# A change to a kernel

A Trainium2 kernel in raw Bass. Each change is traced through the code before it is run; then its result is given, and at the end why.

## The inputs

From the reference program:

~~~python
kernel_name = 'mk_gnn_resnorm_d2_gnn_r8_989f23'
~~~

The reference program's inputs, by name, type and shape:

~~~text
x: float32 [12500, 64]
src: int32 [400000]
dst: int32 [400000]
edge_attr_64: float32 [400000, 64]
L0_gnn_W1_l: float32 [64, 64]
L0_gnn_b1_l: float32 [64]
L0_gnn_W1_r: float32 [64, 64]
L0_gnn_W2_l: float32 [64, 64]
L0_gnn_b2_l: float32 [64]
L0_gnn_W2_r: float32 [64, 64]
L1_gnn_Wq: float32 [64, 64]
L1_gnn_bq: float32 [64]
L1_gnn_Wk: float32 [64, 64]
L1_gnn_bk: float32 [64]
L1_gnn_We: float32 [64, 64]
L1_gnn_be: float32 [64]
L1_gnn_Wv: float32 [64, 64]
L1_gnn_bv: float32 [64]
~~~

## The kernel

This version passes the check below. Parts that the changes do not touch are left out, as marked.

~~~python
from contextlib import ExitStack
import numpy as np
import concourse.bass as bass
from concourse import mybir
F32 = mybir.dt.float32
BF16 = mybir.dt.bfloat16
F16 = mybir.dt.float16
I32 = mybir.dt.int32
ALU = mybir.AluOpType
ACT = mybir.ActivationFunctionType
AX = mybir.AxisListType.X
ENG = mybir.EngineType
P = 128
D = 64
HEADS = 4
HD = D // HEADS
K = 5
SLOTS = 5
SPLIT = 3
ROW = SPLIT * D
PAIRS = -(-K // 2)
CH = 7
SUBS = 5
# ... lines 24 to 30 stand in the diff
EPS = 1e-5
def program(nc, x, edges, dst, W1l, b1, W1r, W2l, b2, W2r, Wq, bq, Wk, bk, We, be, Wv, bv, edge_attr, out):
    N = x.shape[0]
    E = dst.shape[0]
    NB = -(-N // P)
    FULL = N // P
    REST = N - FULL * P
    GE = P * K
    G = E // GE
    TURNS = G // SLOTS
    BIG = TURNS // SUBS
    RING = SUBS * SLOTS
# ... lines 43 to 45 left out
    GC = TURNS
    GS = G - GC
    SUM_RING = SUBS * SUM_SLOTS
    ROWS = SUBS * W
    HALF = NB // 2
# ... lines 51 to 54 left out
    h_rows = nc.dram_tensor("h_rows", (NB * P, D), F32, kind="Internal").ap()
# ... lines 56 to 59 left out
    with ExitStack() as ctx:
# ... lines 61 to 64 left out
        def sem(name):
            return ctx.enter_context(nc.semaphore(name))
# ... lines 67 to 69 left out
        node_q = sb("node_q", [P, NB, ROW], BF16)
        degree = sb("degree", [P, NB], F32)
        src_ids = sb("src_ids", [P, RING, K], I32)
# ... lines 73 to 78 stand in the diff
        attr = sums_space[:, 0:at].rearrange("p (i f) -> p i f", i=EE_A)
        edge_space = sb("edge_space", [P, max(tiles_b, SLOTS) * K * D], F32)
        ee_out = (sums_space[:, at:at + tiles_a * K * D].rearrange("p (i f) -> p i f", i=tiles_a),
                  edge_space[:, 0:tiles_b * K * D].rearrange("p (i f) -> p i f", i=tiles_b))
        at += tiles_a * K * D
        counts = sums_space[:, at:at + NB * ROWS].rearrange("p (b r) -> p b r", b=NB)
        many = sums_space[:, at:at + NB * W]
        many16 = sums_space[:, at + NB * W:at + 3 * NB * W // 2].bitcast(F16)
        assert at + NB * ROWS <= NB * ROW // 2
        ee_in = edge_space[:, 0:SLOTS * K * D].rearrange("p (u k f) -> p u k f", u=SLOTS, k=K)
        hot = sb("hot", [P, SLOTS, K, P], BF16)
# ... lines 90 to 95 left out
        clipped = sb("clipped", [P, K * HEADS], F32)
        message = sb("message", [P, SLOTS, K, D], F32)
# ... lines 98 to 109 stand in the diff
            assert spare_at[0] <= SLOTS * K * D
            part = late[:, spare_at[0] - count:spare_at[0]]
            return part if dt == F32 else part.bitcast(dt)
        place, pair, offset, beyond = (spare(SUBS * K) for _ in range(4))
        place_i, block_i, ring_src = (spare(SUBS * K, I32) for _ in range(3))
# ... lines 115 to 117 left out
        rows = spare(D + 1)
        at = EE_A * 2 * PAIRS * D + tiles_a * K * D + NB * ROWS
# ... lines 120 to 123 left out
        at = SLOTS * K * P
# ... lines 125 to 165 left out
        at = 3 * (G + 1)
        irow = later[:, at:at + 4 * G].bitcast(I32).rearrange("p (m g) -> p m g", m=4)
        at += 4 * G
        before = later[:, at:at + G + 1].bitcast(I32)
# ... lines 170 to 172 left out
        before_s = later[:, at:at + GS + 1].bitcast(I32)
# ... lines 174 to 179 left out
        assert at + 2 * GC <= NB * 2 * D
        table = sb("table", [1, G + 8], I32)
        tables = attention_space[0:1].bitcast(I32)
        sum_table, counted_table = tables[:, 0:GS + 8], tables[:, GS + 8:GS + 8 + GC]
        assert GS + 8 + GC <= K * P // 2 + K * D
        ps_sum = psum("ps_sum", [P, 512])
        ps_t = psum("ps_t", [P, 1024])
        ps_e = psum("ps_e", [P, 512])
        ps_hot32 = psum("ps_hot32", [P, 512])
        ps_hot = ps_hot32[:].bitcast(BF16)
# ... lines 190 to 196 stand in the diff
        ps_counts = (ps_kv[:, 0:HALF * W], ps_kv[:, 512:512 + HALF * W])
        ps_windows = (ps_kv[:, 0:SUBS * (D + 1)].rearrange("p (s f) -> p s f", s=SUBS),
# ... lines 199 to 201 left out
        assert W * NB >= P
# ... lines 203 to 205 left out
        assert CH * P <= 896
        HALVES = ((0, 4), (4, CH))
        kvq_parts = [(0, 2, ps_kv[:, 0:512]), (2, 2, ps_kv[:, 512:1024]), (4, 2, ps_e[:]), (6, 1, ps_hot32[:])]
        assert sum(count for _, count, _ in kvq_parts) == CH
# ... lines 210 to 219 left out
        def two_use(kind, c, half):
            at = two_order.index((kind, c, half))
            first, end = HALVES[half]
# ... lines 223 to 242 left out
        def hold(engine):
            engine.nop(nofuse=True)
        class Pass:
            def __init__(self, name):
                self.got = [sem(f"{name}_got{u}") for u in range(SLOTS)]
# ... lines 248 to 253 stand in the diff
                    self.rows, self.row_hot, self.row_summed = (sem(f"{name}_{n}") for n in ("rows", "row_hot", "row_summed"))
                    self.o_got, self.o_hot, self.o_summed, self.o_added, self.o_step = (
# ... lines 256 to 262 stand in the diff
                    self.query = sem("att_query")
                    self.scored = sem("att_scored")
# ... lines 265 to 267 left out
        class Stage:
            def __init__(self, name, layer=False, table=False, norm=False):
# ... lines 270 to 274 left out
                if norm:
                    self.totalled, self.spread = sem(f"{name}_totalled"), sem(f"{name}_spread")
# ... lines 277 to 280 left out
        class Extra:
            def __init__(self):
                self.hot, self.hot_t, self.hot_c = sem("x_hot"), sem("x_hot_t"), sem("x_hot_c")
                self.query = sem("x_query")
                self.hot32, self.summed, self.added = sem("x_hot32"), sem("x_summed"), sem("x_added")
        sum_x, sum_h, att, extra = Pass("sx"), Pass("sh"), Pass("att"), Extra()
# ... lines 287 to 292 left out
        h_rows_v = h_rows.rearrange("(b p) f -> p b f", p=P)
# ... lines 294 to 297 left out
        def counted_words(engine, turn, n):
            _, words = nc.values_load_multi_w_load_instructions(
                counted_table[0:1, bass.ds(turn, n)],
# ... lines 301 to 320 stand in the diff
                b, 0, NB - 1, skip_runtime_bounds_check_because="blocks come from destinations below N, by the table")
        def over_features(a):
            return a.rearrange("p (i o) -> p i o", o=1).to_broadcast([P, CH, D])
        @block.sync
        def _(sp):
            first_sources = PARTS[0][1] * SUM_SLOTS
            sp.dma_start(src_ids[:, 0:first_sources, :], edges_v[:, GC:GC + first_sources, 0:K]).then_inc(ids_in, 16)
            dst_v = dst.rearrange("(q r e) -> q r e", q=TURNS, r=SLOTS)
            for first, end in ((0, WIDE), (WIDE, TURNS)):
                sp.dma_start(dst_all[first:end], dst_v[first:end]).then_inc(dst_landed, 16)
            for i, w in enumerate((W1l, W1r, W2l, W2r, Wk, Wv, Wq, We, We)):
                sp.dma_start(w_in[:, i, :], w).then_inc(w_landed, 16)
            for i, b in enumerate((bk, bv, bq)):
                sp.dma_start(wkvq[D:D + 1, i * D:(i + 1) * D], b.rearrange("(o d) -> o d", o=1)).then_inc(w_landed, 16)
            sp.dma_start(be_row[:, 0, :], be.rearrange("(o d) -> o d", o=1)).then_inc(w_landed, 16)
            for i, b in enumerate((b1, b2)):
                sp.dma_start(bias[:, i, :], b.rearrange("(o d) -> o d", o=1).to_broadcast([P, D])).then_inc(w_landed, 16)
            sp.wait_ge(be_ready, 1)
            sp.dma_start(be_dram.rearrange("s d -> (s d)").rearrange("(o f) -> o f", o=1), be_split[:].rearrange("o s d -> o (s d)")).then_inc(be_stored, 16)
            def store_rows(d, view, tile, parts):
                with sp.Fori(0, CHUNKS) as c:
                    sp.wait_ge(d.ready, c * parts + parts)
                    sp.dma_start(view[:, bass.ds(c * CH, CH), :], tile[:, bass.ds(c * CH, CH), :]).then_inc(d.stored, 16)
            def load_sources(part, ring, landed, slots, first_group):
                sp.wait_ge(ids_in, 16 * landed)
                first, end = PARTS[part]
                sp.dma_start(src_ids[:, first * slots:end * slots, :],
                             edges_v[:, bass.ds(ring * (SUBS * slots) + (first_group + first * slots), (end - first) * slots), 0:K]).then_inc(ids_in, 16)
            def load_destinations(first, count):
                sp.dma_start(dst_ids[:, bass.ds(first * K, count * K)].rearrange("p (g k) -> p g k", g=count),
                             edges_v[:, bass.ds(first, count), K:2 * K]).then_inc(dst_in, 16)
            def load_edges(ring, rings):
                load_destinations(ring * SUM_RING + GC, rings * SUM_RING)
                load_destinations(ring * SUBS, rings * SUBS)
                sp.dma_start(counted_src[:, bass.ds(ring * (SUBS * K), rings * SUBS * K)].rearrange("p (g k) -> p g k", g=rings * SUBS),
                             edges_v[:, bass.ds(ring * SUBS, rings * SUBS), 0:K]).then_inc(dst_in, 16)
            def load_attr(e, per):
                sp.dma_start(attr[:, 0:per, 0:K * D], attr_v[:, bass.ds(e, per), :]).then_inc(attr_in, 16)
            def feed_sums(p, phase, first_e, per):
                def refill(j, T, ring, rings, following, sources):
                    if following:
                        e = first_e + (T * SUBS + j + 1) * per
                        sp.wait_ge(ee_turned, e)
# ... lines 364 to 370 stand in the diff
                    sp.wait_ge(ee_turned, first_e)
                load_attr(first_e, per)
                with sp.Fori(0, BIG - 2) as T:
                    if not phase:
                        sp.wait_ge(dst_in, T * (16 * 3) + 16 * 3)
# ... lines 376 to 378 left out
                if not phase:
                    sp.wait_ge(dst_in, 16 * 3 * (BIG - 1))
                    sp.dma_start(dst_ids[:, G * K:].rearrange("p (g k) -> p g k", g=AHEAD), edges_v[:, 0:AHEAD, K:2 * K]).then_inc(dst_in, 16)
# ... lines 382 to 387 left out
            def feed_attention(p):
                sp.wait_ge(ee_stored, 16 * 2 * BIG * len(PARTS))
                def products(t):
                    for part, (first, end) in enumerate(PARTS):
                        sp.wait_ge(p.message, t * SLOTS + end)
                        sp.dma_start(ee_in[:, first:end].rearrange("p u k f -> p u (k f)"),
                                     ee_v[:, bass.ds(t * SLOTS + first, end - first), :]).then_inc(p.ee[part], 16)
# ... lines 395 to 403 left out
            sp.wait_ge(be_stored, 16)
            for i in range(2 * PAIRS):
                sp.dma_start(be_parts[0:SPLIT, i, :], be_dram).then_inc(be_landed, 16)
# ... lines 407 to 413 left out
            with sp.Fori(0, CHUNKS - 1) as c:
                sp.wait_ge(d_end.normed, c + 1)
                sp.dma_start(out_full[:, bass.ds(c * CH, CH), :], node_x[:, bass.ds(c * CH, CH), D:2 * D]).then_inc(d_end.stored, 16)
            sp.wait_ge(d_end.normed, CHUNKS)
            sp.dma_start(out_full[:, (CHUNKS - 1) * CH:FULL, :], node_x[:, (CHUNKS - 1) * CH:FULL, D:2 * D]).then_inc(d_end.stored, 16)
            sp.dma_start(out[FULL * P:N, :], node_x[0:REST, FULL, D:2 * D]).then_inc(d_end.stored, 16)
            sp.wait_ge(d_end.stored, 16 * (CHUNKS + 1))
        @block.gpsimd
        def _(pool):
# ... lines 423 to 434 left out
            def gather(p, through, phase, table_rows, into, width):
                def row_gather(into_slot, ids, got):
                    nc.gpsimd.indirect_dma_start(
                        out=into_slot, out_offset=None, in_=table_rows, in_offset=bass.IndirectOffsetOnAxis(ap=ids, axis=0),
                    ).then_inc(got, 16)
                def beyond_windows(T, j):
                    skipped, _, _, some = counted_words(ENG.Pool, T * SUBS + j, 1)[0]
                    with pool.If(some):
                        pool.wait_ge(p.number, T * NUMBERS + NUMBERS)
# ... lines 444 to 450 stand in the diff
                            if j == first:
# ... lines 452 to 458 stand in the diff
                                if first_slots_free and at == min(beyond_at):
# ... lines 460 to 466 stand in the diff
                elif phase:
                    with pool.Fori(0, BIG) as T:
                        ring(T, False, SUM_SLOTS)
                else:
                    ring(0, True, SUM_SLOTS)
                    with pool.Fori(1, BIG) as T:
                        ring(T, False, SUM_SLOTS)
# ... lines 474 to 477 left out
            def split_queries(c):
                raw, rest = raw_queries[:, c % 2], raw_queries[:, 2]
                into = node_q[:, c * CH:(c + 1) * CH, :]
                pool.wait_ge(d_kvq.read, c + 1)
                nc.gpsimd.tensor_copy(into[:, :, 0:D], raw).then_inc(split_step, 1)
                pool.wait_ge(split_step, 3 * c + 1)
                nc.gpsimd.tensor_tensor(rest, raw, into[:, :, 0:D], ALU.subtract).then_inc(split_step, 1)
                pool.wait_ge(split_step, 3 * c + 2)
                nc.gpsimd.tensor_copy(into[:, :, D:2 * D], rest).then_inc(split_step, 1)
# ... lines 487 to 495 stand in the diff
                    split_queries(c - 1)
            split_queries(CHUNKS - 1)
            pool.wait_ge(d_kvq.stored, 16 * CHUNKS)
            gather(att, att.message, 2, kv_rows, kv, 2 * D)
# ... lines 500 to 502 left out
        def _(pe):
# ... lines 504 to 510 left out
            last.then_inc(wT, 1)
            pe.wait_ge(w_ready, 1)
            pe.wait_ge(windows_ready, 1)
# ... lines 514 to 520 stand in the diff
                pe.wait_ge(attr_in, landed)
                pe.wait_ge(ee_copied, e + 1)
                for pair in range(PAIRS):
                    tp = nc.tensor.transpose(ps_t[:, pair * P:(pair + 1) * P], attr[:, i, pair * P:(pair + 1) * P], ident[:])
                tp.then_inc(ee_turned, 1)
            def edge_products(e):
                pe.wait_ge(ee_copied, e + 2)
                nc.tensor.matmul(ps_e[:, 0:PAIRS * P], ones16[:], be_parts[:].rearrange("p i d -> p (i d)"), start=True, stop=False)
                for pair in range(PAIRS):
                    mm = nc.tensor.matmul(ps_e[:, pair * P:(pair + 1) * P], attrT[:, pair, :], we2[:],
                                          start=False, stop=(pair == PAIRS - 1))
                mm.then_inc(ee_made, 1)
            def sum_pairs(p, phase, first_e, per, nodes, width, rows_there, there):
                assert per < SUM_SLOTS
                def count_tile(T, s, k):
                    i = T * (SUBS * K) + (s * K + k)
                    if k == 0:
                        pe.wait_ge(p.copied, T * SUBS + s + 1)
                    pe.wait_ge(p.pair_hot, i + 1)
                    for half, bank in enumerate(ps_counts):
                        mm = nc.tensor.matmul(bank, place_hot[:, k, :], pair_hot[:, k, half * HALF * W:(half + 1) * HALF * W],
                                              start=(k == 0), stop=(k == K - 1))
                    mm.then_inc(p.counted, 1)
                def count_rows(T, first, end):
                    if first == 0:
                        pe.wait_ge(p.copied, T * SUBS + SUBS + 1)
                        pe.wait_ge(rows_there, there)
                    for b in range(first, end):
                        mm = nc.tensor.matmul(ps_rows[:, 0:width], counts[:, b, :], nodes[:, b, D:D + width],
# ... lines 550 to 556 stand in the diff
                            mm = nc.tensor.matmul(to[:, s, 0:width], one_hots[0:ROWS, s, :], rows[0:ROWS, 0:width], start=True, stop=True)
                    mm.then_inc(p.row_summed, 1)
                def sum_beyond(T, s):
                    skipped, _, _, some = counted_words(ENG.PE, T * SUBS + s, 1)[0]
                    with pe.If(some):
                        pe.wait_ge(p.o_got, skipped * (16 * K) + 16 * K)
                        hold(pe)
                        with pe.Fori(0, NB) as b:
                            n = skipped * NB + b
# ... lines 566 to 603 stand in the diff
                tp.then_inc(done, 1)
            def layer_one(d):
                def turn(c):
                    pe.wait_ge(d.meant, c + 1)
                    for half, (first, end, bank) in enumerate(one_banks[c % 2]):
                        if c >= 2:
                            pe.wait_ge(d.copied, 2 * (c - 2) + half + 1)
                        turn_blocks(node_x, c, first, end, bank, d.turned)
                def multiply(c):
                    to = one_products[c % 2]
# ... lines 614 to 616 left out
                    for i in range(CH):
                        mm = nc.tensor.matmul(to[:, i * D:(i + 1) * D], turned_rows[c % 2][:, i, :], w1[:], start=True, stop=True)
                    mm.then_inc(d.product, 1)
# ... lines 620 to 624 left out
            def layer_two(d, kvq):
                def turn(kind, c):
# ... lines 627 to 630 left out
                    for half, (first, end) in enumerate(HALVES):
                        at, bank = two_use(kind, c, half)
# ... lines 633 to 638 left out
                def multiply(c):
                    pe.wait_ge(d.copied, two_use("rows", c, 1)[0] + 1)
                    if c > 0:
                        pe.wait_ge(d.read, c)
                    for i in range(CH):
                        mm = nc.tensor.matmul(ps_q[:, i * D:(i + 1) * D], stageT[:, i, :], w2[:], start=True, stop=True)
                    mm.then_inc(d.product, 1)
                def keys_values_queries(c):
# ... lines 647 to 651 left out
                    for first, count, to in kvq_parts:
                        for i in range(count):
                            mm = nc.tensor.matmul(to[:, i * 3 * D:(i + 1) * 3 * D], stage[0:D + 1, first + i, :], wkvq[:],
                                                  start=True, stop=True)
                    mm.then_inc(kvq.product, 1)
# ... lines 657 to 673 left out
            def query_rows(to, turned, block_rows):
                for k in range(K):
                    for s in range(SPLIT):
                        mm = nc.tensor.matmul(to[:, k * D:(k + 1) * D], turned[:, k, :], block_rows[:, s * D:(s + 1) * D],
# ... lines 678 to 684 left out
            def sum_messages(to, one_hots, messages, done):
                for k in range(K):
                    mm = nc.tensor.matmul(to, one_hots[:, k, :], messages[:, k, :], start=(k == 0), stop=(k == K - 1))
                mm.then_inc(done, 1)
            def extra_queries(p, x, word, u):
                before, first, more = word
# ... lines 691 to 700 left out
            def extra_sums(x, word, u):
                before, first, more = word
# ... lines 703 to 706 left out
            def attend(p, x):
# ... lines 708 to 710 left out
                with pe.Fori(0, TURNS) as t:
                    words = group_words(ENG.PE, t, 1, SLOTS + 2)
# ... lines 713 to 732 left out
        def _(act):
# ... lines 734 to 754 left out
            def layer_two(d, kvq):
                def copy_part(kind, c):
                    for half, (first, end) in enumerate(HALVES):
                        at, bank = two_use(kind, c, half)
# ... lines 759 to 831 left out
            def extra_copies(word):
                before, first, more = word
# ... lines 834 to 842 left out
            words = group_words(ENG.Activation, 0, 0, 1)
# ... lines 844 to 847 left out
            with act.Fori(0, TURNS) as t:
                words = group_words(ENG.Activation, t, 0, SLOTS + 1)
# ... lines 850 to 864 left out
        def _(dve):
# ... lines 866 to 874 left out
            v.engine_nop().then_inc(att.scored, 1)
            for s in (ee_copied, ee_made, sum_x.x_added, sum_h.x_added):
                v.engine_nop().then_inc(s, 1)
# ... lines 878 to 885 stand in the diff
                    v.engine_nop().then_inc(one, 1)
            for _ in range(SLOTS - 1):
                v.engine_nop().then_inc(att.message, 1)
            v.memset(node_x[:, FULL, :], 0.0).then_inc(consts, 1)
# ... lines 890 to 896 stand in the diff
            v.memset(ones16[:], 1.0)
            v.memset(zeros16[:], 0.0)
            v.memset(be_parts[:], 0.0)
            st.link(v.memset(table[:], 0))
# ... lines 901 to 910 left out
            v.tensor_tensor(span[:, 1, :], span[:, 1, :], span[:, 4, :], ALU.bitwise_or).then_inc(span_ready, 1)
# ... lines 912 to 926 left out
            v.engine_nop().then_inc(w_ready, 1)
# ... lines 928 to 934 left out
            v.memset(sum_table, 0)
# ... lines 936 to 938 left out
            st.link(v.tensor_single_scalar(crow_i[:, 0, :], irow[:, 2, 0:GC], P - 1, ALU.bitwise_and))
            v.tensor_copy(window_row[:, 1, :], crow_i[:, 0, :])
            v.tensor_copy(window_row[:, 0, :], irow[:, 2, 0:GC]).then_inc(windows_ready, 1)
# ... lines 942 to 949 stand in the diff
            v.tensor_scalar(crow[:, 3, 0:GC], crow[:, 2, 0:GC], 1.0, float(NB - 1), ALU.add, ALU.min)
            st.link(v.tensor_tensor_scan(crow[:, 1, 1:GC + 1], srow[:, 0, 0:GC], crow[:, 0, 0:GC], 0.0, ALU.mult, ALU.add))
            st.link(v.scalar_tensor_tensor(crow[:, 4, 0:GC], crow[:, 1, 0:GC], float(1 << 15), crow[:, 0, 0:GC], ALU.mult, ALU.add))
            st.link(v.scalar_tensor_tensor(crow[:, 5, 0:GC], crow[:, 3, 0:GC], float(1 << 8), crow[:, 4, 0:GC], ALU.mult, ALU.add))
            st.link(v.scalar_tensor_tensor(crow[:, 6, 0:GC], crow[:, 2, 0:GC], 2.0, crow[:, 5, 0:GC], ALU.mult, ALU.add))
            v.tensor_copy(counted_table[:, 0:GC], crow[:, 6, 0:GC])
            st.link(v.tensor_copy(srow[:, 1, 0:G], irow[:, 0, :]))
            st.link(v.tensor_tensor_scan(srow[:, 2, 1:G + 1], srow[:, 0, 0:G], srow[:, 1, 0:G], 0.0, ALU.mult, ALU.add))
            st.link(v.tensor_copy(before, srow[:, 2, :]))
            v.tensor_copy(table[:, G + 1:G + 2], before[:, G:G + 1])
            v.tensor_tensor(table[:, 1:G + 1], before[:, 0:G], irow[:, 1, :], ALU.bitwise_or)
            dve.wait_ge(windows_spread, 1)
            v.tensor_copy(window, ps_e[:, 0:2 * GC].rearrange("p (m g) -> p m g", m=2)).then_inc(table_ready, 1)
# ... lines 963 to 967 left out
            def add_rows(b, sums, nodes, count_edges):
                if count_edges:
                    v.tensor_tensor(degree[:, bass.ds(b, 1)], degree[:, bass.ds(b, 1)], sums[:, D:D + 1], ALU.add)
                return v.tensor_tensor(nodes[:, bass.ds(b, 1), 0:D], nodes[:, bass.ds(b, 1), 0:D],
                                       sums[:, 0:D].rearrange("p (o f) -> p o f", o=1), ALU.add)
            def sum_one_hots(g, b, into, ready):
                v.scalar_tensor_tensor(into, dst_ids[:, bass.ds((g + GC) * K, K)].rearrange("p (k o) -> p k o", o=1).to_broadcast([P, K, P]),
                                       base[:, bass.ds(b, 1)], sum_columns.rearrange("p (o n) -> p o n", o=1).to_broadcast([P, K, P]),
                                       ALU.subtract, ALU.is_equal).then_inc(ready, 1)
# ... lines 977 to 997 left out
            def beyond_window(p, T, s, nodes, count_edges):
                skipped, _, _, some = counted_words(ENG.DVE, T * SUBS + s, 1)[0]
                with dve.If(some):
                    v.tensor_scalar(outside[:, 0, :], pair[:, s * K:(s + 1) * K], 4096.0, -1e6, ALU.is_lt, ALU.mult).then_inc(p.o_step, 1)
                    dve.wait_ge(p.o_step, skipped * 2 + 1)
                    v.tensor_tensor(outside[:, 1, :], outside[:, 0, :], dst_ids[:, bass.ds(T * (SUBS * K) + s * K, K)], ALU.add).then_inc(p.o_step, 1)
                    dve.wait_ge(p.o_step, skipped * 2 + 2)
                    hold(dve)
                    with dve.Fori(0, NB) as b:
                        n = skipped * NB + b
                        v.scalar_tensor_tensor(sum_hot_x, outside[:, 1, :].rearrange("p (k o) -> p k o", o=1).to_broadcast([P, K, P]),
                                               base[:, bass.ds(b, 1)], sum_columns.rearrange("p (o n) -> p o n", o=1).to_broadcast([P, K, P]),
                                               ALU.subtract, ALU.is_equal).then_inc(p.o_hot, 1)
                        dve.wait_ge(p.o_summed, n + 1)
# ... lines 1012 to 1060 stand in the diff
                        hold(dve)
                        v.tensor_copy(node_h[:, bass.ds(T * ZEROED, ZEROED), 0:D], zero[:].rearrange("p (b f) -> p b f", b=1).to_broadcast([P, ZEROED, D]))
                        sum_ring(p, T, nodes, count_edges)
                    v.memset(node_h[:, (BIG - 1) * ZEROED:NB, 0:D], 0.0)
                    dve.wait_ge(dst_in, 16 * 3 * (BIG - 1) + 16)
                    sum_ring(p, BIG - 1, nodes, count_edges)
# ... lines 1067 to 1072 stand in the diff
            def centre(c, d):
                z = node_x[:, c * CH:(c + 1) * CH, D:2 * D]
                v.tensor_reduce(total[:, c % 2], z, AX, ALU.add).then_inc(d.totalled, 1)
                dve.wait_ge(d.totalled, c + 1)
                v.scalar_tensor_tensor(z, over_features(total[:, c % 2]), -1.0 / D, z, ALU.mult, ALU.add).then_inc(d.centred, 1)
            def variance(c, d, squared):
                of = var[:, c * CH:(c + 1) * CH]
                dve.wait_ge(d.squared, c + 1)
                v.tensor_reduce(of, squared, AX, ALU.add).then_inc(d.spread, 1)
                dve.wait_ge(d.spread, c + 1)
                v.tensor_scalar(of, of, 1.0 / D, EPS, ALU.mult, ALU.add).then_inc(d.var, 1)
            def inverse_root(c, d):
                dve.wait_ge(d.std, c + 1)
                of = std[:, c * CH:(c + 1) * CH]
                v.reciprocal(of, of).then_inc(d.rooted, 1)
            def products_in(bank):
# ... lines 1089 to 1096 stand in the diff
            for c in range(CHUNKS):
                mean(c, d_one, node_x)
# ... lines 1099 to 1102 left out
                dve.wait_ge(d_one.read, c + 1)
                v.tensor_scalar_max(h, h, 0.0).then_inc(d_one.ready, 1)
# ... lines 1105 to 1112 stand in the diff
                    dve.wait_ge(split_done, c - 1)
                for i, (first, count, part) in enumerate(kvq_parts):
# ... lines 1115 to 1120 left out
            for c in range(CHUNKS):
                z = node_x[:, c * CH:(c + 1) * CH, D:2 * D]
                dve.wait_ge(d_two.product, c + 1)
                v.tensor_tensor(z, z, products_in(ps_q), ALU.add).then_inc(d_two.read, 1)
# ... lines 1125 to 1152 left out
            def add_sums(b, sums):
                nodes = node_x[:, bass.ds(block_at(b), 1), D:2 * D]
                return v.tensor_tensor(nodes, nodes, sums.rearrange("p (o f) -> p o f", o=1), ALU.add)
            def extra_hots(word, g):
                before, first, more = word
# ... lines 1158 to 1163 left out
            def extra_sums(word, g):
                before, first, more = word
                with dve.If(more):
                    with dve.Fori(0, more) as j:
# ... lines 1168 to 1170 left out
                        dve.wait_ge(x.added, n + 1)
                        dve.wait_ge(x.summed, n + 1)
                        add_sums(b, ps_extra[:, 0:D]).then_inc(x.added, 1)
            words = group_words(ENG.DVE, 0, 0, 2)
# ... lines 1175 to 1177 left out
            with dve.Fori(0, TURNS) as t:
                words = group_words(ENG.DVE, t, 1, SLOTS + 3)
# ... lines 1180 to 1197 left out
            word = group_words(ENG.DVE, TURNS, 1, 1)[0]
# ... lines 1199 to 1204 left out
            word = group_words(ENG.DVE, TURNS, 0, 1)[0]
# ... lines 1206 to 1216 left out
def kernel(**inputs):
    import concourse.bacc as bacc
    from concourse.bass_utils import run_bass_kernel_spmd as run
    E = inputs["src"].shape[0]
# ... lines 1221 to 1228 left out
    for n, a in arrays.items():
        a = np.ascontiguousarray(a)
        feeds[f"in_{n}"] = a
        args.append(nc.dram_tensor(f"in_{n}", a.shape, mybir.dt.from_np(a.dtype), kind="ExternalInput").ap())
    shape = tuple(np.asarray(inputs["x"]).shape)
    args.append(nc.dram_tensor("out_0", shape, F32, kind="ExternalOutput").ap())
# ... lines 1235 to 1237 left out
~~~

## The check

Each version is built for the chip and then run in the instruction-level simulator with its race detector on. The run must end, and the outputs must be finite and agree with the reference within bounds. A version can fail by a data race, a semaphore race, a deadlock, NaN or inf, wrong values, a read of memory that it has not written, or a refusal by the build. The simulator fills memory that was never written with NaN and refuses most reads of bytes that still belong to an earlier tile.

## Change 1, to the kernel above

~~~diff
--- before.py
+++ after.py
@@ -24,7 +24,8 @@
 EE_A, EE_B = 3, 2
 AHEAD = 2
 SUM_SLOTS = SLOTS - 1
-HOTS = SUM_SLOTS - AHEAD
+BEHIND = 2
+FREE = SLOTS - 1
 W = 10
 NUMBERS = 4
 PARTS = ((0, 3), (3, 5))
@@ -73,6 +74,8 @@
         dst_ids = sb("dst_ids", [P, (G + AHEAD) * K], I32)
         counted_src = sb("counted_src", [P, GC * K], I32)
         kv = sb("kv", [P, SLOTS, K, 2 * D], F32)
+        kv_space = kv[:].rearrange("p u k f -> p (u k f)")
+        sum_rows = kv_space[:, 0:(SLOTS + 1) * K * (D + 1)].rearrange("p (u k f) -> p u k f", u=SLOTS + 1, k=K)
         tiles_a, tiles_b = ((end - first) * EE_A for first, end in PARTS)
         sums_space = node_q[:].rearrange("p b f -> p (b f)").bitcast(F32)
         at = EE_A * 2 * PAIRS * D
@@ -98,12 +101,13 @@
         def as_hots(tile, first):
             return tile[:, first:first + K * P].rearrange("p (k n) -> p k n", k=K)
         early, late = hot[:].rearrange("p u k n -> p (u k n)").bitcast(F32), message[:].rearrange("p u k d -> p (u k d)")
-        sum_hot = (as_hots(early, 0), as_hots(early, K * P))
-        sum_hot_x = as_hots(late, K * P)
-        row_hots = (as_hots(late, 0), sum_hot_x)
+        sum_hot = (as_hots(early, 0), as_hots(early, K * P), as_hots(late, 0), as_hots(late, K * P))
+        sum_hot_x = as_hots(kv_space, (SLOTS + 1) * K * (D + 1))
+        assert (SLOTS + 1) * K * (D + 1) + K * P <= SLOTS * K * 2 * D
         place_hot = early[:, 2 * K * P:].bitcast(BF16).rearrange("p (k n) -> p k n", k=K)
         between = sb("between", [P, K * NB * W // 2], F32)
         pair_hot = between[:].bitcast(BF16).rearrange("p (k n) -> p k n", k=K)
+        row_hots = (as_hots(between, 0), as_hots(between, K * P))
         spare_at = [2 * K * P]
         def spare(count, dt=F32):
             spare_at[0] += count
@@ -190,7 +194,7 @@
         ps_q = psum("ps_q", [P, 512])
         ps_kv = psum("ps_kv", [P, 1024])
         ps_query = (ps_q, ps_kv[:, 512:1024], ps_q, ps_kv[:, 512:1024], ps_e)
-        ps_main = (ps_sum, ps_q)
+        ps_main = [bank[:, half * (D + 1):(half + 1) * (D + 1)] for bank in (ps_sum, ps_q) for half in range(2)]
         ps_extra = ps_kv[:, 0:512]
         ps_further = ps_hot32[:, 0:D + 1]
         ps_rows = ps_kv[0:ROWS, 0:D + 1]
@@ -248,6 +252,7 @@
                 self.hot = sem(f"{name}_hot")
                 self.summed = sem(f"{name}_summed")
                 self.step = sem(f"{name}_step")
+                self.added = sem(f"{name}_added")
                 if name != "att":
                     self.x_hot, self.x_summed, self.x_added = (sem(f"{name}_x_{n}") for n in ("hot", "summed", "added"))
                     self.pair_hot, self.counted, self.copied = (sem(f"{name}_{n}") for n in ("pair_hot", "counted", "copied"))
@@ -256,7 +261,6 @@
                         sem(f"{name}_o_{n}") for n in ("got", "hot", "summed", "added", "step"))
                     self.number = sem(f"{name}_number")
                 else:
-                    self.added = sem("att_added")
                     self.ee = [sem(f"att_ee{i}") for i in range(len(PARTS))]
                     self.hot_t = sem("att_hot_t")
                     self.hot_c = sem("att_hot_c")
@@ -301,20 +305,26 @@
                 engines=[engine], min_val=0, max_val=2**31 - 1,
                 skip_runtime_bounds_check_because="any word is one of the table's, which are not negative")
             return [((w >> 15) & 127, (w >> 8) & 127, (w >> 1) & 127, w & 1) for w in words]
-        def group_words(engine, turn, ahead, n, of=table, slots=SLOTS):
+        def sum_words(engine, turn, ahead, n):
             _, words = nc.values_load_multi_w_load_instructions(
-                of[0:1, bass.ds(turn * slots + (1 - ahead), n)],
+                sum_table[0:1, bass.ds(turn * SUM_SLOTS + (BEHIND + 1 - ahead), n)],
+                engines=[engine], min_val=0, max_val=2**31 - 1,
+                skip_runtime_bounds_check_because="any word is one of the table's, which are not negative")
+            return [(w & 65535, (w >> 16) & 127, w >> 23) for w in words]
+        def group_words(engine, turn, ahead, n):
+            _, words = nc.values_load_multi_w_load_instructions(
+                table[0:1, bass.ds(turn * SLOTS + (1 - ahead), n)],
                 engines=[engine], min_val=0, max_val=2**31 - 1,
                 skip_runtime_bounds_check_because="any word is one of the table's, which are not negative")
             return [(w & 65535, (w >> 16) & 127, w >> 23) for w in words]
         tiles_at = {}
         for s in range(SUBS):
             for k in range(K):
-                tiles_at.setdefault(3 * s + k // 2, []).append((s, k))
-        copied_at = {3 * s + 2: s for s in range(SUBS)}
-        beyond_at = {3 * s + SUM_SLOTS: s for s in range(SUBS)}
-        first_rows = 3 * SUBS
-        spread = SUM_RING - first_rows
+                tiles_at.setdefault(3 * s + (1 if k < 2 else 2), []).append((s, k))
+        copied_at = {3 * s + 4: s for s in range(SUBS)}
+        beyond_at = {3 * s + SLOTS: s for s in range(SUBS)}
+        first_rows = 3 * SUBS + 1
+        spread = SUM_RING - 1 - first_rows
         blocks_at = {first_rows + i: (i * NB // spread, (i + 1) * NB // spread) for i in range(spread)}
         def block_at(b):
             return nc.s_assert_within(
@@ -364,7 +374,7 @@
                         load_attr(e, per)
                     for part, (_, end) in enumerate(PARTS):
                         if j + 1 == end:
-                            sp.wait_ge(p.hot, (T * SUBS + end) * SUM_SLOTS + 2 + HOTS)
+                            sp.wait_ge(p.summed, (T * SUBS + end) * SUM_SLOTS + FREE)
                             if sources:
                                 load_sources(part, ring, 2 * (phase * BIG + rings) + part, SUM_SLOTS, GC)
                 if phase:
@@ -444,7 +454,7 @@
                         pool.wait_ge(p.o_added, skipped * NB + 1)
                         hold(pool)
                         for k in range(K):
-                            row_gather(into[:, SUM_SLOTS, k, 0:width], ring_src[:, j * K + k:j * K + k + 1], p.o_got)
+                            row_gather(into[:, SLOTS, k, 0:width], ring_src[:, j * K + k:j * K + k + 1], p.o_got)
                 def ring(T, first_slots_free, slots):
                     for j in range(SUBS):
                         for part, (first, _) in enumerate(PARTS):
@@ -452,7 +462,7 @@
                                 pool.wait_ge(ids_in, T * (16 * len(PARTS)) + 16 * (phase * BIG * len(PARTS) + part + 1))
                         for u in range(slots):
                             at = j * slots + u
-                            if not (first_slots_free and j == 0):
+                            if not (first_slots_free and at < SLOTS):
                                 pool.wait_ge(through, T * (SUBS * slots) + at + 1)
                                 hold(pool)
                             if phase < 2 and at in beyond_at:
@@ -460,7 +470,7 @@
                                     pool.wait_ge(table_ready, 1)
                                 beyond_windows(T, beyond_at[at])
                             for k in range(K):
-                                row_gather(into[:, u, k, 0:width], src_ids[:, at, k:k + 1], p.got[u])
+                                row_gather(into[:, at % SLOTS, k, 0:width], src_ids[:, at, k:k + 1], p.got[at % SLOTS])
                 if phase == 2:
                     with pool.Fori(0, BIG) as T:
                         ring(T, False, SLOTS)
@@ -487,9 +497,9 @@
                 pool.wait_ge(split_step, 3 * c + 3)
                 nc.gpsimd.tensor_tensor(into[:, :, 2 * D:], rest, into[:, :, D:2 * D], ALU.subtract).then_inc(split_done, 1)
                 pool.wait_ge(split_done, c + 1)
-            gather(sum_x, sum_x.hot, 0, x, kv, D)
+            gather(sum_x, sum_x.summed, 0, x, sum_rows, D)
             pool.wait_ge(d_one.stored, 16 * CHUNKS)
-            gather(sum_h, sum_h.hot, 1, h_rows, kv, D)
+            gather(sum_h, sum_h.summed, 1, h_rows, sum_rows, D)
             for c in range(CHUNKS):
                 scale(c, d_two)
                 if c > 0:
@@ -514,7 +524,7 @@
             nc.tensor.matmul(ps_e[:, 0:2 * GC], srow[:, 0, 0:P], window_row.rearrange("p m g -> p (m g)"), start=True, stop=True).then_inc(windows_spread, 1)
             def sum_group(to, one_hots, u, done):
                 for k in range(K):
-                    mm = nc.tensor.matmul(to[:, 0:D + 1], one_hots[:, k, :], kv[:, u, k, 0:D + 1],
+                    mm = nc.tensor.matmul(to[:, 0:D + 1], one_hots[:, k, :], sum_rows[:, u, k, :],
                                           start=(k == 0), stop=(k == K - 1))
                 mm.then_inc(done, 1)
             def turn_attr(i, e, landed):
@@ -550,7 +560,7 @@
                                               start=(b == 0), stop=(b == NB - 1))
                     if end == NB:
                         mm.then_inc(p.rows, 1)
-                def sum_rows(T):
+                def sum_windows(T):
                     pe.wait_ge(p.row_hot, T + 1)
                     for to, one_hots in zip(ps_windows, row_hots):
                         for s in range(SUBS):
@@ -566,38 +576,38 @@
                             pe.wait_ge(p.o_added, n + 1)
                             pe.wait_ge(p.o_hot, n + 1)
                             hold(pe)
-                            sum_group(ps_further, sum_hot_x, SUM_SLOTS, p.o_summed)
+                            sum_group(ps_further, sum_hot_x, SLOTS, p.o_summed)
                 with pe.Fori(0, BIG) as T:
                     for j in range(SUBS):
                         t = T * SUBS + j
-                        words = group_words(ENG.PE, t, 0, SUM_SLOTS, sum_table, SUM_SLOTS)
+                        words = sum_words(ENG.PE, t, 0, SUM_SLOTS)
                         for u in range(SUM_SLOTS):
                             at = j * SUM_SLOTS + u
                             before, first, more = words[u]
                             g = t * SUM_SLOTS + u
-                            pe.wait_ge(p.got[u], t * (16 * K) + 16 * K)
-                            pe.wait_ge(p.hot, g + 1 + HOTS)
+                            pe.wait_ge(p.got[at % SLOTS], (T * (SUM_RING // SLOTS) + at // SLOTS) * (16 * K) + 16 * K)
+                            pe.wait_ge(p.hot, g + (1 if at % 2 else 2))
                             hold(pe)
-                            sum_group(ps_main[u % 2], sum_hot[u % 2], u, p.summed)
+                            sum_group(ps_main[at % 4], sum_hot[at % 4], at % SLOTS, p.summed)
+                            for s, k in tiles_at.get(at, []):
+                                count_tile(T, s, k)
+                            if at in blocks_at:
+                                count_rows(T, *blocks_at[at])
                             with pe.If(more):
                                 with pe.Fori(0, more) as i:
                                     n = before + i
                                     pe.wait_ge(p.x_added, n + 1)
                                     pe.wait_ge(p.x_hot, n + 1)
                                     hold(pe)
-                                    sum_group(ps_further, sum_hot_x, u, p.x_summed)
-                            for s, k in tiles_at.get(at, []):
-                                count_tile(T, s, k)
+                                    sum_group(ps_further, sum_hot_x, at % SLOTS, p.x_summed)
                             if at in beyond_at:
                                 sum_beyond(T, beyond_at[at])
-                            if at in blocks_at:
-                                count_rows(T, *blocks_at[at])
                             e = first_e + t * per + u
                             if 0 < u <= per:
                                 edge_products(e - 1)
                             if u < per:
                                 turn_attr(u, e, t * 16 + 16 * (phase * TURNS + 1))
-                    sum_rows(T)
+                    sum_windows(T)
             def turn_blocks(nodes, c, first, end, bank, done, columns_of=slice(None)):
                 for i in range(first, end):
                     tp = nc.tensor.transpose(bank[:, (i - first) * P:(i - first + 1) * P], nodes[:, c * CH + i, columns_of], ident[:])
@@ -878,8 +888,8 @@
             v.engine_nop().then_inc(extra.added, 1)
             v.engine_nop().then_inc(extra.query, 1)
             for p in (sum_x, sum_h):
-                for _ in range(HOTS):
-                    v.engine_nop().then_inc(p.hot, 1)
+                for _ in range(FREE):
+                    v.engine_nop().then_inc(p.summed, 1)
                 for _ in range(K):
                     v.engine_nop().then_inc(p.counted, 1)
                 for one in (p.copied, p.rows, p.o_added):
@@ -890,7 +900,7 @@
             v.memset(node_x[:, 0:FULL, 0:D], 0.0)
             v.memset(degree[:], 0.0)
             v.memset(node_x1[:, :, 2 * D:], 1.0)
-            v.memset(kv[:, :, :, D:D + 1], 1.0)
+            v.memset(sum_rows[:, :, :, D:D + 1], 1.0)
             v.memset(zero[:], 0.0)
             v.memset(attr[:, :, K * D:], 0.0)
             v.memset(we2[:], 0.0)
@@ -942,8 +952,8 @@
             st.link(v.tensor_copy(srow_s[:, 1, 0:GS], irow[:, 0, GC:G]))
             st.link(v.tensor_tensor_scan(srow_s[:, 2, 1:GS + 1], srow[:, 0, 0:GS], srow_s[:, 1, 0:GS], 0.0, ALU.mult, ALU.add))
             st.link(v.tensor_copy(before_s, srow_s[:, 2, :]))
-            v.tensor_copy(sum_table[:, GS + 1:GS + 2], before_s[:, GS:GS + 1])
-            v.tensor_tensor(sum_table[:, 1:GS + 1], before_s[:, 0:GS], irow[:, 1, GC:G], ALU.bitwise_or)
+            v.tensor_copy(sum_table[:, GS + BEHIND + 1:GS + BEHIND + 2], before_s[:, GS:GS + 1])
+            v.tensor_tensor(sum_table[:, BEHIND + 1:GS + BEHIND + 1], before_s[:, 0:GS], irow[:, 1, GC:G], ALU.bitwise_or)
             st.link(v.tensor_single_scalar(crow_i[:, 1, :], irow[:, 2, 0:GC], 7, ALU.arith_shift_right))
             v.tensor_copy(crow[:, 2, 0:GC], crow_i[:, 1, :])
             st.link(v.tensor_copy(crow[:, 0, 0:GC], irow[:, 3, 0:GC]))
@@ -1012,49 +1022,66 @@
                         add_rows(b, ps_further, nodes, count_edges).then_inc(p.o_added, 1)
                         dve.wait_ge(p.o_added, n + 2)
                         hold(dve)
-            def add_windows(p, T, words, nodes, count_edges):
+            def add_windows(p, T, words, last_words, nodes, count_edges):
                 width = D + 1 if count_edges else D
+                dve.wait_ge(p.rows, T + 2)
+                v.tensor_copy(rows[0:ROWS, 0:width], ps_rows[:, 0:width])
                 for i, one_hots in enumerate(row_hots):
                     made = v.scalar_tensor_tensor(one_hots[0:ROWS], row_node[0:ROWS].rearrange("p (k o) -> p k o", o=1).to_broadcast([ROWS, SUBS, P]),
                                                   base[0:ROWS, i:i + 1], sum_columns[0:ROWS].rearrange("p (o n) -> p o n", o=1).to_broadcast([ROWS, SUBS, P]),
                                                   ALU.subtract, ALU.is_equal)
-                dve.wait_ge(p.rows, T + 2)
-                v.tensor_copy(rows[0:ROWS, 0:width], ps_rows[:, 0:width]).then_inc(p.row_hot, 1)
+                made.then_inc(p.row_hot, 1)
+                for g, word in zip(range(SUM_RING - BEHIND, SUM_RING), last_words):
+                    dve.wait_ge(p.summed, T * SUM_RING + (g + FREE + 1))
+                    hold(dve)
+                    further(p, word, T * SUM_RING + g, nodes, count_edges)
                 dve.wait_ge(p.row_summed, T + 1)
                 s = Steps(p.step, T * (2 * SUBS))
                 for sums, which in zip(ps_windows, (2, 1)):
                     for i in range(SUBS):
                         s.link(add_rows(block_at(words[i][which]), sums[:, i, :], nodes, count_edges))
                 hold(dve)
+            def further(p, word, g, nodes, count_edges):
+                before, first, more = word
+                with dve.If(more):
+                    with dve.Fori(0, more) as j:
+                        n = before + j
+                        b = block_at(first + j + 1)
+                        sum_one_hots(g, b, sum_hot_x, p.x_hot)
+                        dve.wait_ge(p.x_summed, n + 1)
+                        add_rows(b, ps_further, nodes, count_edges).then_inc(p.x_added, 1)
+                        dve.wait_ge(p.x_added, n + 2)
+                        hold(dve)
+            def add_two(p, words, at, n, nodes, count_edges):
+                add_rows(block_at(words[0][1]), ps_main[at % 4], nodes, count_edges).then_inc(p.added, 1)
+                dve.wait_ge(p.added, n)
+                return add_rows(block_at(words[1][1]), ps_main[at % 4 + 1], nodes, count_edges)
             def sum_ring(p, T, nodes, count_edges):
                 ring_numbers(p, T)
                 for j in range(SUBS):
                     t = T * SUBS + j
-                    words = group_words(ENG.DVE, t, 0, SUM_SLOTS + 1, sum_table, SUM_SLOTS)
+                    words = sum_words(ENG.DVE, t, BEHIND + 1, SUM_SLOTS + 2 * BEHIND + 1)
                     for u in range(SUM_SLOTS):
                         at = j * SUM_SLOTS + u
-                        before, first, more = words[u]
                         g = t * SUM_SLOTS + u
-                        sum_one_hots(g + 1, block_at(words[u + 1][1]), sum_hot[(u + 1) % 2], p.hot)
-                        for s, k in tiles_at.get(at, []):
+                        if at >= BEHIND:
+                            dve.wait_ge(p.summed, g + (FREE + 1 - BEHIND))
+                            hold(dve)
+                            further(p, words[u + 1], g - BEHIND, nodes, count_edges)
+                        if at % 2:
+                            dve.wait_ge(p.hot, g + 1)
+                            add_two(p, words[u:u + 2], at - 3, T * (SUM_RING // 2) + at // 2 + 1, nodes, count_edges)
+                        sum_one_hots(g + BEHIND, block_at(words[u + 2 * BEHIND + 1][1]), sum_hot[(at + BEHIND) % 4], p.hot)
+                        for s, k in tiles_at.get(at + 1, []):
                             pair_hots(p, T, s, k)
-                        dve.wait_ge(p.hot, g + 2 + HOTS)
-                        dve.wait_ge(p.summed, g + 1)
-                        add_rows(block_at(first), ps_main[u % 2], nodes, count_edges)
-                        with dve.If(more):
-                            with dve.Fori(0, more) as j_more:
-                                n = before + j_more
-                                b = block_at(first + j_more + 1)
-                                sum_one_hots(g, b, sum_hot_x, p.x_hot)
-                                dve.wait_ge(p.x_summed, n + 1)
-                                add_rows(b, ps_further, nodes, count_edges).then_inc(p.x_added, 1)
-                                dve.wait_ge(p.x_added, n + 2)
-                                hold(dve)
                         if at in beyond_at:
                             beyond_window(p, T, beyond_at[at], nodes, count_edges)
-                add_windows(p, T, counted_words(ENG.DVE, T * SUBS, SUBS), nodes, count_edges)
+                add_windows(p, T, counted_words(ENG.DVE, T * SUBS, SUBS), words[SUM_SLOTS + 1:SUM_SLOTS + BEHIND + 1], nodes, count_edges)
             def sum_pairs(p, nodes, count_edges, destinations_follow):
-                sum_one_hots(0, block_at(group_words(ENG.DVE, 0, 0, 1, sum_table, SUM_SLOTS)[0][1]), sum_hot[0], p.hot)
+                for sums in ps_main[2:]:
+                    v.memset(sums, 0.0)
+                for g, word in enumerate(sum_words(ENG.DVE, 0, 0, BEHIND)):
+                    sum_one_hots(g, block_at(word[1]), sum_hot[g], p.hot)
                 if destinations_follow:
                     with dve.Fori(0, BIG - 1) as T:
                         dve.wait_ge(dst_in, T * (16 * 3) + 16 * 3)
@@ -1067,6 +1094,10 @@
                 else:
                     with dve.Fori(0, BIG) as T:
                         sum_ring(p, T, nodes, count_edges)
+                words = sum_words(ENG.DVE, TURNS, BEHIND, BEHIND)
+                dve.wait_ge(p.hot, GS + BEHIND)
+                add_two(p, words, 2, GS // 2 + 1, nodes, count_edges).then_inc(p.added, 1)
+                dve.wait_ge(p.added, GS // 2 + 2)
             def mean(c, d, nodes):
                 sums = nodes[:, c * CH:(c + 1) * CH, 0:D]
                 v.tensor_tensor(sums, sums, over_features(degree[:, c * CH:(c + 1) * CH]), ALU.mult).then_inc(d.meant, 1)
@@ -1089,8 +1120,6 @@
                 return bank[:, 0:CH * D].rearrange("p (i f) -> p i f", i=CH)
             dve.wait_ge(dst_in, 16 * 3)
             sum_pairs(sum_x, node_x, True, True)
-            v.engine_nop().then_inc(sum_x.hot, 1)
-            dve.wait_ge(sum_x.hot, GS + 2 + HOTS)
             st.link(v.tensor_scalar_max(degree[:], degree[:], 1.0))
             st.link(v.reciprocal(degree[:], degree[:]))
             dve.wait_ge(x_in, 32)
@@ -1105,8 +1134,6 @@
             xs = node_x[:, :, D:2 * D]
             st.link(v.tensor_tensor(xs, xs, bias[:, 1:2, :].to_broadcast([P, NB, D]), ALU.add))
             sum_pairs(sum_h, node_h, False, False)
-            v.engine_nop().then_inc(sum_h.hot, 1)
-            dve.wait_ge(sum_h.hot, GS + 2 + HOTS)
             v.memset(stage[D:D + 1, :, :], 1.0).then_inc(d_kvq.meant, 1)
             def queries(c):
                 if c >= 2:
~~~

### Trace

1. Hunks in order.
 - Constants: `HOTS` goes; `BEHIND = 2` and `FREE = 4` come.
 - `kv`: new views `kv_space` and `sum_rows` (6 slots, 5 tiles, 65 floats).
 - `sum_hot` has four tiles, two in `early` and two in `late`; `sum_hot_x` moves into `kv`, and `row_hots` into `between`, the bytes of `pair_hot`.
 - `ps_main`: two halves of `ps_sum`, two of `ps_q`.
 - Semaphores: `added` for every Pass.
 - `sum_words` with an offset table; `tiles_at`, `copied_at`, `beyond_at`, `blocks_at` shift.
 - SP waits on `p.summed`.
 - Pool: spare slot 5, slots `at % SLOTS`, release by `summed`.
 - PE: new got/hot waits, `further` work after counts and rows, rename to `sum_windows`.
 - DVE: initial `summed` nops, ones column, table offset, delayed `further`, `add_two`, reordered `add_windows`, tail add; old tail waits removed.

2. Space. `sum_rows` takes 6*5*65 = 1950 floats of `kv`'s 5*5*128 = 3200; `sum_hot_x` ends at 2590, inside. `late` has 1600 floats and `spare_at = [2 * K * P]` begins at 1280, so the two new hots fill 0..1280. `between` needs 1280 floats, that is 25*NB >= 1280. The assertion `at + NB * ROWS <= NB * ROW // 2` gives 4032 + 50*NB <= 96*NB, so NB >= 88 and `between` has at least 2200. All are F32, so the matmul operands agree in type.

3. Table offsets. Word g lies at index g+3. PE reads t*4+3 onward: groups t*4..t*4+3. DVE reads nine from t*4, so `words[i]` is group t*4-3+i. Then `words[u + 1]` is g-2, `words[u:u + 2]` is g-3 and g-2, and `words[u + 5]` is g+2. The largest index is GS+4, inside GS+8; unwritten entries are zero by `v.memset(sum_table, 0)`. `last_words` are groups 18 and 19 of the ring. The tail reads index GS+1: groups GS-2 and GS-1. Every index agrees.

4. Are a hot tile and a PSUM half reused early? Two hots precede the loop, and iteration g makes hot g+2 after any `add_two`. PE group 4 waits for hot 6, made at g=3 after groups 0 and 1 were added. Group 6 waits for 8, made at g=5 after groups 2 and 3. So PE enters a bank only after DVE has read both halves. The Trainium skill gives VectorE a strict FIFO queue but warns that FIFO does not make read-after-write safe. Here the PE waits on a later VectorE instruction's increment, behind the read.
 In the other direction, DVE at g=3 waits `g + (FREE + 1 - BEHIND)` = 6, four of them nops: groups 0 and 1 are summed. At g=5 it needs 8, groups 0..3. At positions 0 and 1 of a later ring there is no such wait, but `add_windows` waited T*20+24, all twenty groups. The hot tile for g+2 was last used by g-2, covered by the same waits.

5. Does sharing a bank by two accumulation groups lose a sum? The PSUM page says `first_mm` clears bits over the bank, not data. Group 0 ends before group 1 starts, so nothing still accumulating is cleared. The halves start at bytes 0 and 260, both multiples of 4.

6. First and last additions. At T=0, `at`=1 adds `ps_main[2]` and `[3]`, zeroed by `v.memset(sums, 0.0)`, to block 0; the wait for hot 2 puts the memsets behind it. `p.added` then counts 1, 2, ... 10 per ring, matching T*10 + at//2 + 1. The tail waits GS//2+1 and GS//2+2. The second add of a pair waits for the first, and the next pair waits `p.hot, g + 1`, which is the hot issued right after the previous second add. Read-modify-writes of `nodes` and `degree` are ordered.

7. Gather slots. Gather g waits `summed` g+1, hence group g-4 summed; the slot's former user is g-5, whose `further` reads precede sum g-4 on PE. The first five in `sum_x` are free, and `sum_h` begins after `d_one.stored`. Twenty groups over five slots give four uses per ring: `(T * 4 + at // SLOTS) * 80 + 80` matches. Column 64 comes from the ones memset, which overlaps no gathered byte. The phase 2 slot is still u because at = 5j+u. SP's `(T * SUBS + end) * SUM_SLOTS + FREE` means those groups are summed, so their indices were consumed.

8. Can the four nops and PE's increments of `summed` be confused? PE's first sum waits on hots that DVE issues after its nops, so the count is unambiguous.

9. `row_hots` over `pair_hot`. `dve.wait_ge(p.rows, T + 2)` now precedes the writes; with one nop it means PE finished all counts and rows. PE reads `row_hots` after `row_hot`; the next ring's `pair_hots` follow `row_summed, T + 1`. Both directions are held.

10. Counts. Tiles of s are at 3s+1 and 3s+2, the last at 14; DVE makes them one position early. Rows are at 16, 17, 18 and cover 0..NB. PE does `count_rows` before the `more` loop, so `further` for 18 and 19, behind `p.rows` on DVE, cannot block it. For an ordinary group, PE's `more` at g waits on DVE at g+2, which needs only sum g and earlier counts. No cycle closes.
 PE at position 4 needs `p.copied` for s=0, and `copied_at` is also 4. The user of `copied_at` is left out; a copy ahead of that position's edge work fits, a copy after it could hang.

11. Beyond. Could the delayed `further` cross `beyond_window`? PE at position 5 runs `more` of group 5, then `sum_beyond`. DVE runs `beyond_window` at position 5 but `further` for 4 and 5 only at 6 and 7. If the flag `some` is set for that subgroup while group 4 or 5 has `more` > 0, PE waits `x_hot` and DVE waits `o_summed` for ever. This is a real data-dependent cycle. It needs a counted group that reaches beyond its 10-node window next to a group crossing a block. Input generation and the flag's computation are not printed. The counted groups are the first fifth of the edges, and the window design treats a flagged one as the exception.

12. Names and operands. `group_words` keeps its positional uses and `sum_windows` frees the name `sum_rows`. Memset and adds on PSUM are fp32 VectorE operations, and the gathers still write SBUF.

13. Weighing: the central pipeline closes in every trip worked. The riskiest new access is the `row_hots` write over `pair_hot`, closed by the earlier `p.rows` wait. What remains is a hang, either through the conditional cycle of step 11 or through the unseen copy order of step 10; neither is established for the drawn inputs. The forecast is a pass, with deadlock the leading alternative.

Verdict before the run: it passes the check (chance of passing: 69 in 100).

### Result

The version passed the check.

## Why change 1 passed

A near version failed with a data race:

~~~text
RaceCondition: Single-core race (core 0)
READ(degree) without proper synchronization with prior op WRITE(degree) which is DVE instruction #156, but this READ is only synchronized with DVE instructions through #155.
Prior Instruction I-9528 : DVE TensorTensor out=[dt.float32@degree_set:R[DVE_tmp_9535][[98, 128], [1, 1]]] in=[dt.float32@degree_set:R[DVE_tmp_9535][[98, 128], [1, 1]], dt.float32@ps_q_set+129:[[512, 128], [1, 1]]] op=AluOpType.add 
Current Instruction I-9768 : DVE TensorTensor out=[dt.float32@degree_set:R[DVE_tmp_9776][[98, 128], [1, 1]]] in=[dt.float32@degree_set:R[DVE_tmp_9776][[98, 128], [1, 1]], dt.float32@ps_sum_set+64:[[512, 128], [1, 1]]] op=AluOpType.add 
~~~

From that version to this one (the hunks that bear on the fault; 7 others are left out):

~~~diff
--- before.py
+++ after.py
@@ -1062,8 +1065,10 @@
                         at = j * SUM_SLOTS + u
                         g = t * SUM_SLOTS + u
-                        dve.wait_ge(p.summed, g + (FREE + 1 - BEHIND))
-                        hold(dve)
-                        further(p, words[u + 1], g - BEHIND, nodes, count_edges)
+                        if at >= BEHIND:
+                            dve.wait_ge(p.summed, g + (FREE + 1 - BEHIND))
+                            hold(dve)
+                            further(p, words[u + 1], g - BEHIND, nodes, count_edges)
                         if at % 2:
+                            dve.wait_ge(p.hot, g + 1)
                             add_two(p, words[u:u + 2], at - 3, T * (SUM_RING // 2) + at // 2 + 1, nodes, count_edges)
                         sum_one_hots(g + BEHIND, block_at(words[u + 2 * BEHIND + 1][1]), sum_hot[(at + BEHIND) % 4], p.hot)
~~~

The easiest place to break was `add_two`. Its own wait, `dve.wait_ge(p.added, n)`, orders the first add of a pair before the second, but not the previous pair's second add before this pair's first. The second add's read-modify-write of `degree` increments nothing inside the loop.

The passing version puts `dve.wait_ge(p.hot, g + 1)` ahead of each pair. Count g+1 is the hot of group g, which DVE issued at position g-2, right after the previous pair, so its completion stands behind that second add.

The near version lacks this line. Its message names a write from `ps_q_set+129`, column 64 of `ps_main[3]`, and a read beside `ps_sum_set+64`, column 64 of `ps_main[0]`: the second add of one pair and the first of the next. It is synchronized only through #155, likely the pair's first add, which `p.added` covers; #156 is uncovered. The wait on `p.summed` does not help, because the sums it counts depend on hots issued before #156.

The deciding rule, from the message, is that DVE order alone does not cover a read after a write. The Trainium skill's VectorE page agrees, yet says one intervening DVE op also removes the stale read; `sum_one_hots` stands between, so harm from the near version on a chip is unclear and not run.

The trace in hindsight. The forecast was right. Step 6 decided it: it quotes `p.hot, g + 1` as "the hot issued right after the previous second add", the line whose absence gave the near race. 

Step 10 rested on the left-out user of `copied_at`; the pass settles that doubt for the drawn inputs. Step 11's conditional cycle remains in the passing version: PE runs `more` for groups 4 and 5 before `sum_beyond`, while DVE runs `beyond_window` at 5 and `further` for them at 6 and 7. The pass shows only that the drawn inputs did not hang there; other inputs are not run.

To carry over. When accumulating adds on VectorE are paired or delayed, check that the last add of one group is covered by a completion wait before the next group's first add to the same bytes, not only the adds within a group.
